# A change to a kernel

A Trainium2 kernel in raw Bass. Each change is traced through the code before it is run; then its result is given, and at the end why.

## The inputs

From the reference program:

~~~python
kernel_name = 'mk_metaformer_d1_conv_nchw384_0df0a3'
~~~

The reference program's inputs, by name, type and shape:

~~~text
x: float32 [8, 384, 32, 32]
L0_conv_qkv_w: float32 [384, 1152]
L0_conv_qkv_b: float32 [1152]
L0_conv_proj_w: float32 [384, 384]
L0_conv_proj_b: float32 [384]
L0_conv_mlp_w1: float32 [2, 192]
L0_conv_mlp_b1: float32 [192]
L0_conv_mlp_w2: float32 [192, 8]
L0_conv_mlp_b2: float32 [8]
L0_ffn_W1: float32 [1536, 384]
L0_ffn_b1: float32 [1536]
L0_ffn_W2: float32 [384, 1536]
L0_ffn_b2: float32 [384]
~~~

## The kernel

This version passes the check below. Parts that the changes do not touch are left out, as marked.

~~~python
from contextlib import ExitStack
import concourse.bass as bass
from concourse import mybir
F32 = mybir.dt.float32
F16 = mybir.dt.float16
BF16 = mybir.dt.bfloat16
I32 = mybir.dt.int32
ALU = mybir.AluOpType
ACT = mybir.ActivationFunctionType
AX_X = mybir.AxisListType.X
ABSMAX = bass.bass_isa.ReduceOp.absmax
P = 128
B, C, HT, WD = 8, 384, 32, 32
N = HT * WD
KC = C // P
HEADS = 8
D = C // HEADS
PAIRS = HEADS // 2
NT = N // P
RT = P // WD
HALF = 512
MLP = max(32, C // 2)
MH = MLP // 2
FF = 4 * C
FK = FF // P
QB, QEPS = 128.0, 1e-5
CLIP = QB - QEPS
GROUPS = 5
FB = (B // GROUPS) * GROUPS
G1, G2 = FF // GROUPS, C // GROUPS
WS = 16.0
SCALE = D ** -0.5 / (WS * WS)
CS = 2048.0
NR, ND, NDP = HT + NT * RT - RT, 2 * HT - 1, 2 * HT
Z = 6
RING = 3
MX_AT = [0, 3, 3, 3, 3, 3, 1, 0]
QK_ORDER = [0, 3, 1, 4, 2, 5]
PREPARE = {(0, 2): ("mean",), (0, 4): ("var",), (0, 6): ("rstd",),
# ... lines 40 to 65 left out
FIRST_MAX = [("m", PAIRS, hh, i) for hh in range(2) for i in range(NT)]
LN_TILES = [("mean",), ("var",), ("rstd",)]
QK_TILES = [("qk", t) for t in QK_ORDER]
V_TILES = [("v", t) for t in range(NT // 2)]
PROLOGUE = (QK_TILES[0:4] + FIRST_MAX[0:3] + QK_TILES[4:5] + FIRST_MAX[3:6] + QK_TILES[5:6] + FIRST_MAX[6:10]
# ... lines 71 to 74 left out
def image_tiles(prepare):
    return [t for t in image_steps(prepare) if t[0] not in ("pv", "sums")]
class Round:
    def __init__(self, names, before, times=1, own=()):
# ... lines 79 to 85 left out
        self.after = [a + times * u for a, u in zip(before, self.uses)]
        self.n = 0
    def at(self, n):
        self.n = n
        return self
    def count(self, tile):
        slot, c = self.place[tile]
        return slot, (c if isinstance(self.n, int) else self.n * self.uses[slot] + c)
def tile_waits(bufs, ready, free):
    def taken(eng, tile, r):
        slot, c = r.count(tile)
        eng.wait_ge(free[slot], c + 1)
        return bufs[slot], ready[slot]
    def filled(eng, tile, r):
        slot, c = r.count(tile)
        eng.wait_ge(ready[slot], c + 1)
        return bufs[slot], free[slot]
    def read(eng, tile, r, into=None):
        slot, c = r.count(tile)
        if into is None or r.place[into][0] != slot:
            eng.wait_ge(free[slot], c + 2)
    return taken, filled, read
def metaformer(nc, x, qkv_w, qkv_b, proj_w, proj_b, mlp_w1, mlp_b1, mlp_w2, mlp_b2, W1, b1, W2, b2, out):
    x_v = x.rearrange("b (k p) h w -> b p k (h w)", p=P)
    out_v = out.rearrange("b (k p) h w -> b p k (h w)", p=P)
    tab = nc.dram_tensor("tab", (HEADS, ND * NDP), F32, kind="Internal").ap()
    tabr = nc.dram_tensor("tabr", (HEADS, ND * NDP), BF16, kind="Internal").ap()
    win = nc.dram_tensor("win", (WD, HEADS, ND, WD), F32, kind="Internal").ap()
    winr = nc.dram_tensor("winr", (WD, HEADS, ND, WD), BF16, kind="Internal").ap()
    qk_d = nc.dram_tensor("qk_d", (B, 2, 2 * C, N), F16, kind="Internal").ap()
    with ExitStack() as top:
        def sbuf(ctx, name, shape, dt=F32):
            return ctx.enter_context(nc.sbuf_tensor(name, shape, dt))
        ident = sbuf(top, "ident", [P, P])
        mean_w = sbuf(top, "mean_w", [P, P])
        xn = sbuf(top, "xn", [P, 2, KC, N], F16)
        L = {
# ... lines 123 to 129 left out
        ring = [top.enter_context(nc.psum_tensor(f"ring{i}", [P, 2 * HALF], F32)) for i in range(RING)]
        acc = top.enter_context(nc.psum_tensor("acc", [P, 2 * HALF], F32))
        with ExitStack() as att:
            T = {
# ... lines 134 to 145 left out
        with ExitStack() as ffn:
            T = {
# ... lines 148 to 150 left out
                "b2s": sbuf(ffn, "b2s", [P, KC]),
            }
            with ExitStack() as ctx:
                setup_ffn(nc, ctx, sbuf, T, ident, mean_w, ring, acc, W1, b1, W2, b2)
            with ExitStack() as ctx:
                feed_forward(nc, ctx, sbuf, T, L, ident, mean_w, ring, acc, out_v)
def setup_attention(nc, ctx, sbuf, T, L, ident, mean_w, ring, acc, x_v, qkv_w, qkv_b, proj_w, proj_b,
                    mlp_w1, mlp_b1, mlp_w2, mlp_b2, tab, tabr):
    def sem(name):
        return ctx.enter_context(nc.semaphore(name))
    NG, PTS = 8, ND * NDP
    CH = PTS // NG
# ... lines 163 to 175 left out
        sem(n) for n in ("loads", "wp_in", "wload", "cst", "pads", "gridi", "grid_in", "gridf"))
# ... lines 177 to 179 left out
    S = {n: sem("s_" + n) for n in ("x_in", "xc_ready", "sq_ready", "summed", "rstd_ready", "xn_ready", "xh_ready",
                                    "xl_ready")}
    ready, free = ([None] * RING + [sem(f"s_{n}")] for n in ("ready", "free"))
    taken, filled, read = tile_waits([*ring, acc], ready, free)
    r = Round(LN_TILES, [0] * (RING + 1), 1, set(LN_TILES))
    LN_PE = {0: "mean", 3: "var", 4: "rstd"}
    LN_DVE = {0: "mean", 4: "var", 5: "rstd"}
    LN_ACT = {1: "mean", 4: "var", 6: "rstd"}
    W_AT = 2
    block = ctx.enter_context(nc.Block())
    @block.sync
    def _(sp):
        with nc.allow_non_contiguous_dma(reason="biases by partition"):
            sp.dma_start(w1s[:, :], mlp_w1).then_inc(loads, 16)
            sp.dma_start(b1c[:, :], mlp_b1.rearrange("(a p) -> p a", a=2)).then_inc(loads, 16)
            sp.dma_start(w2c[:, :, :], mlp_w2.rearrange("(a p) n -> p a n", a=2)).then_inc(loads, 16)
            sp.dma_start(b2c[:, :], mlp_b2.rearrange("(p a) -> p a", a=1)).then_inc(loads, 16)
            sp.dma_start(T["qkb"][:, :], qkv_b[0:2 * C].rearrange("(k p) -> p k", p=P)).then_inc(loads, 16)
            sp.dma_start(pb0[:, :], proj_b.rearrange("(k p) -> p k", p=P)).then_inc(loads, 16)
            sp.wait_ge(gridi, 2)
            sp.dma_start(grid[1:2, :], gx[:, :]).then_inc(grid_in, 16)
            sp.dma_start(xc[:, :, :], x_v[0]).then_inc(S["x_in"], 16)
            sp.dma_start(wtmp[:, :, :], qkv_w.rearrange("(k p) n -> p k n", p=P)).then_inc(wload, 16)
            sp.wait_ge(pads, 2)
            for t in range(2):
                sp.dma_start(T["wp"][64 * t:64 * t + D, :, :],
                             proj_w.rearrange("(p t d) n -> t d p n", t=2, d=D)[t]).then_inc(wp_in, 16)
                sp.dma_start(bv[64 * t:64 * t + D, :],
                             qkv_b[2 * C:3 * C].rearrange("(p t d) -> t d p", t=2, d=D)[t]).then_inc(wp_in, 16)
        sp.wait_ge(tabf, 2 * NG)
        sp.dma_start(tab, tab_s[:, :]).then_inc(tab_out, 16)
        sp.dma_start(tabr[:, 0:PTS - 1], tabr_s[:, 1:PTS]).then_inc(tab_out, 16)
        sp.wait_ge(tab_out, 32)
    @block.gpsimd
    def _(pool):
        nc.gpsimd.iota(grid[:, :], [[1, ND], [0, NDP]], base=-(HT - 1), channel_multiplier=0,
                       allow_small_or_imprecise_dtypes=True).then_inc(gridi, 1)
        nc.gpsimd.iota(gx[:, :], [[0, ND], [1, NDP]], base=-(WD - 1), channel_multiplier=0,
                       allow_small_or_imprecise_dtypes=True).then_inc(gridi, 1)
        nc.gpsimd.memset(T["wp"][:, :, :], 0.0).then_inc(pads, 1)
        nc.gpsimd.memset(bv[:, :], 0.0).then_inc(pads, 1)
        nc.gpsimd.memset(mean_w[:, :], 1.0 / C).then_inc(cst, 1)
        nc.gpsimd.memset(ident[:, :], 0.0).then_inc(cst, 1)
        pool.wait_ge(cst, 2)
        nc.gpsimd.affine_select(out=ident[:, :], in_=ident[:, :], compare_op=ALU.not_equal, fill=1.0, base=0,
                                pattern=[[-1, P]], channel_multiplier=1).then_inc(cst, 1)
        nc.gpsimd.memset(eps[:, 0:1], 1e-6).then_inc(cst, 1)
        nc.gpsimd.memset(eps[:, 1:2], 1e-5).then_inc(cst, 1)
        sum_tiles(nc, pool, 0, S, xc, sq)
        layernorm_pool(nc, pool, 0, S, sq, xc, xn)
    @block.scalar
    def _(act):
        act.sem_inc(free[RING], 1)
        act.wait_ge(cst, 5)
        act.wait_ge(loads, 16 * 6)
        for c in range(NG):
            act.wait_ge(hidp, c + 1)
            if c >= 2:
                act.wait_ge(tabp, c - 1)
            for a in range(2):
                nc.scalar.activation(hid[:, c % 2, a, :], ring[c % 2][0:MH, a * HALF:a * HALF + CH], ACT.Gelu,
                                     bias=b1c[:, a:a + 1]).then_inc(hidr, 1)
            if c in LN_ACT:
                layernorm_act(nc, act, LN_ACT[c], filled, read, 0, r, S, xc, sq, std, eps[:, 0:1], xn)
            if c == W_AT:
                act.wait_ge(wload, 16)
            if 0 <= c - W_AT < KC:
                k = c - W_AT
                nc.scalar.activation(T["wh"][:, k, :], wtmp[:, k, :], ACT.Copy, scale=WS).then_inc(wh_ready, 1)
    @block.tensor
    def _(pe):
        def first_layer(c):
            if c >= 2:
                pe.wait_ge(hidr, 2 * (c - 1))
            for a in range(2):
                last = nc.tensor.matmul(ring[c % 2][0:MH, a * HALF:a * HALF + CH], w1s[:, a * MH:(a + 1) * MH],
                                        grid[:, c * CH:(c + 1) * CH], start=True, stop=True)
            last.then_inc(hidp, 1)
        pe.wait_ge(cst, 5)
        pe.wait_ge(loads, 16 * 6)
        pe.wait_ge(gridf, 1)
        first_layer(0)
        for c in range(NG):
            if c + 1 < NG:
                first_layer(c + 1)
            pe.wait_ge(hidr, 2 * (c + 1))
            if c >= 2:
                pe.wait_ge(tabf, 2 * (c - 1))
            at = (c % 2) * HALF
            for a in range(2):
                last = nc.tensor.matmul(ring[2][0:HEADS, at:at + CH], w2c[:, a, :], hid[:, c % 2, a, :],
                                        start=a == 0, stop=a == 1)
            last.then_inc(tabp, 1)
            if c in LN_PE:
                layernorm_pe(nc, pe, LN_PE[c], taken, 0, r, S, sq, mean_w, ident, rstd)
        pe.wait_ge(wp_in, 16 * 4)
        pe.wait_ge(tabf, 2 * NG)
        for m in range(KC):
            for p in range(PAIRS):
                last = nc.tensor.matmul(ring[2][:, m:m + 1], T["wp"][:, p, m * P:(m + 1) * P], bv[:, p:p + 1],
                                        start=p == 0, stop=p == PAIRS - 1)
        last.then_inc(pbp, 1)
    @block.vector
    def _(dve):
        dve.wait_ge(gridi, 1)
        dve.wait_ge(grid_in, 16)
        nc.vector.tensor_scalar(grid[:, :], grid[:, :], 1.0 / (HT - 1), None, ALU.mult).then_inc(gridf, 1)
        dve.wait_ge(loads, 16 * 6)
        nc.vector.tensor_scalar(T["qkb"][:, :], T["qkb"][:, :], WS, None, ALU.mult).then_inc(wdone, 1)
        for c in range(NG):
            dve.wait_ge(tabp, c + 1)
            half = ring[2][0:HEADS, (c % 2) * HALF:(c % 2) * HALF + CH]
            nc.vector.tensor_scalar(tab_s[:, c * CH:(c + 1) * CH], half, b2c[:, 0:1], None, ALU.add).then_inc(tabf, 1)
            whole = tabr_s[:, :]
            turned = bass.AP(whole.tensor, whole.offset + PTS - 1 - c * CH, [list(whole.ap[0]), [-1, CH]])
            nc.vector.tensor_scalar(turned, half, b2c[:, 0:1], 1.0 / SCALE, ALU.add, ALU.mult).then_inc(tabf, 1)
            if c in LN_DVE:
                layernorm_dve(nc, dve, LN_DVE[c], filled, read, 0, r, S, xc, std, rstd, xc)
            if 0 <= c - W_AT < KC:
                k = c - W_AT
                dve.wait_ge(wh_ready, k + 1)
                nc.vector.scalar_tensor_tensor(out=T["wl"][:, k, :], in0=wtmp[:, k, :], scalar=WS,
                                               in1=T["wh"][:, k, :], op0=ALU.mult, op1=ALU.subtract)\
                    .then_inc(wdone, 1)
        dve.wait_ge(pbp, 1)
        nc.vector.tensor_tensor(T["pb"][:, :], ring[2][:, 0:KC], pb0[:, :], ALU.add).then_inc(wdone, 1)
def attention(nc, ctx, sbuf, T, L, ident, mean_w, ring, acc, x_v, out_v, tab, tabr, win, winr, qk_d):
    def sem(name):
        return ctx.enter_context(nc.semaphore(name))
    first = Round(PROLOGUE, [0] * RING)
# ... lines 310 to 327 left out
    free = [sem(f"free{i}") for i in range(RING)]
    taken, filled, read = tile_waits(ring, ready, free)
    names = ("consts", "x_in", "xc_ready", "sq_ready", "summed", "rstd_ready", "xn_ready", "xh_ready", "xl_ready", "win_out",
             "winr_out", "sh_ready", "res_in", "ur_in", "p_ready", "pv_done", "osb_ready", "stored",
             "step", "image")
    S = {n: sem(n) for n in names}
# ... lines 334 to 337 left out
    block = ctx.enter_context(nc.Block())
    QK_IN, NTILE = 16 * 6, PAIRS * NT * 2
    def tab_rows(t):
        return bass.AP(t.tensor, t.offset + WD - 1, [[ND * NDP, HEADS], [NDP, ND], [-1, WD], [1, WD]])
    def make_windows(sp, t, dst, out):
        sp.dma_start(dst.rearrange("c h a w -> h a c w"), tab_rows(t)).then_inc(S[out], 16)
    def load_bias(sp, p):
# ... lines 345 to 370 left out
    def max_rows(sp, p, r):
        read(sp, ("ct", p), r)
        for hh in range(2):
            sp.dma_start(q2[2 * D:2 * D + 1, p % 2, hh, :],
                         ct[hh * NT:(hh + 1) * NT, p % 2, :]).then_inc(max_in[p % 2], 16)
    @block.sync
    def _(sp):
        def image(b, r, prepare):
            sp.dma_start(xc[:, :, :], x_v[bass.ds(b + 1, 1)].squeeze(0) if prepare else out_v[0])\
                .then_inc(S["x_in"], 16)
            for kind, *at in image_steps(prepare):
                if kind == "qk":
                    store_block(sp, *at, b + 1, r)
                elif kind == "ct":
                    max_rows(sp, *at, r)
                    if at[0] + 1 < PAIRS or prepare:
                        load_window(sp, (at[0] + 1) % PAIRS)
                elif kind == "proj":
                    m, = at
                    read(sp, ("proj", m), r)
                    sp.dma_start(out_v[bass.ds(b, 1), :, m, :].squeeze(0), res[m]).then_inc(S["stored"], 16)
                elif kind == "s" and at[1:] == [1, NT - 1]:
                    p = at[0]
                    if p + 2 < PAIRS or prepare:
                        filled(sp, ("s", p, 1, NT - 1), r)
                        sp.sem_inc(S["image"], 1)
                        if p + 2 >= PAIRS:
                            for i in range(2):
                                sp.wait_ge(st_out[i], b * (32 * KC) + 32 * KC + (32 if p + 2 == PAIRS else 32 * KC))
                        load_pair(sp, (p + 2) % PAIRS, b + (p + 2) // PAIRS)
                    if p == PAIRS - 1:
                        sp.wait_ge(S["stored"], b * (16 * KC) + 1)
                        sp.sem_inc(S["image"], 1)
                        for m in range(KC):
                            sp.dma_start(res[m], x_v[bass.ds(b, 1), :, m, :].squeeze(0)).then_inc(S["res_in"], 16)
        sp.sem_inc(S["stored"], 1)
        make_windows(sp, tabr, winr, "winr_out")
        for n, (_, t) in enumerate(QK_TILES):
            store_block(sp, t, 0, first.at(0))
            if n == 1:
                for i in range(2):
                    sp.wait_ge(st_out[i], 32)
                load_pair(sp, 0, 0)
                sp.wait_ge(S["winr_out"], 16)
                load_window(sp, 0)
            if n == 3:
                make_windows(sp, tab, win, "win_out")
        for i in range(2):
            sp.wait_ge(st_out[i], 32 * KC)
        load_pair(sp, 1, 0)
        sp.wait_ge(S["win_out"], 16)
        load_bias(sp, 0)
        max_rows(sp, PAIRS, first.at(0))
        load_window(sp, 1)
        read(sp, V_TILES[-1], first.at(0))
        with sp.Fori(0, B - 1) as b:
            image(b, body.at(b), True)
        image(B - 1, final.at(0), False)
        sp.wait_ge(S["stored"], 16 * KC * B + 1)
    @block.gpsimd
    def _(pool):
        nc.gpsimd.memset(v[:, :, :, :], 1.0).then_inc(S["consts"], 1)
        pool.wait_ge(S["consts"], 1)
        nc.gpsimd.memset(kh[2 * D:P, :, :, :], CS).then_inc(S["consts"], 1)
        sum_tiles(nc, pool, 0, S, xc, sq)
        pool.wait_ge(S["win_out"], 16)
        for p in range(1, PAIRS):
            load_bias(pool, p)
        layernorm_pool(nc, pool, 0, S, sq, xc, xn)
        with pool.Fori(1, B) as b:
            sum_tiles(nc, pool, b, S, xc, sq)
            layernorm_pool(nc, pool, b, S, sq, xc, xn)
# ... lines 443 to 461 left out
        def max_transpose(p, r):
            buf, done = taken(pe, ("ct", p), r)
            read(pe, ("m", p, 1, NT - 1), r, ("ct", p))
            nc.tensor.transpose(buf[0:2 * NT, 0:P], cm[:, p % 2, :], ident[:, :]).then_inc(done, 1)
# ... lines 466 to 521 left out
        def image(b, r, prepare):
            for kind, *at in image_steps(prepare):
                if kind == "s":
                    p, hh, j = at
                    if (hh, j) == (0, 0):
                        pe.wait_ge(max_in[p % 2], b * 64 + 32 * (p // 2 + 1))
                    scores(p, hh, j, r)
                elif kind == "m":
                    p, hh, i = at
                    if (hh, i) == (0, 0):
                        pe.wait_ge(qk_in[p % 2], b * (2 * QK_IN) + QK_IN * (p // 2 + 1))
                    max_scores(p, hh, i, r)
                elif kind == "ct":
                    max_transpose(*at, r)
                elif kind == "pv":
                    values(*at, b)
                elif kind == "ot":
                    sums_transpose(*at, b, r)
                elif kind == "rb":
                    sums_broadcast(*at, r)
                elif kind == "qk":
                    project_qk(*at, r, b)
                elif kind == "v":
                    project_v(*at, r)
                elif kind == "proj":
                    project_out(*at, r)
                elif (kind,) in LN_TILES:
                    layernorm_pe(nc, pe, kind, taken, b, r, S, sq, mean_w, ident, rstd)
# ... lines 550 to 567 left out
    def _(act):
        def exps(p, hh, j, r):
            k = 2 * NT * p + 2 * j + hh
            read(act, ("s", p, hh, j), r)
            nc.scalar.activation(zp[:, k % Z, :], zp[:, k % Z, :], ACT.Exp).then_inc(S["p_ready"], 1)
        def max_evac(p, r):
            buf, done = filled(act, ("ct", p), r)
            nc.scalar.activation(ct[:, p % 2, :], buf[0:2 * NT, 0:P], ACT.Copy, scale=-1.0 / CS).then_inc(done, 1)
        def qk_high(t, im, r):
            buf, _ = filled(act, ("qk", t), r)
            n = QK_ORDER.index(t)
            if n >= 2:
                act.wait_ge(st_out[n % 2], im * (32 * KC) + 32 * (n // 2))
            nc.scalar.activation(st[:, n % 2, 0, :], buf[:, :], ACT.Identity, bias=qkb[:, t:t + 1])\
                .then_inc(S["sh_ready"], 1)
        def v_evac(t, r):
            buf, done = filled(act, ("v", t), r)
            for f in range(2):
                last = nc.scalar.activation(v[:, 2 * t + f, :, 0:D],
                                            buf[:, f * HALF:f * HALF + C].rearrange("p (h d) -> p h d", d=D),
                                            ACT.Copy, scale=1.0 / WS)
            last.then_inc(done, 1)
        def image(b, r, prepare):
            for kind, *at in image_steps(prepare):
                if kind == "s":
                    exps(*at, r)
                elif kind == "sums":
                    p, = at
                    act.wait_ge(S["pv_done"], b * NTILE + 2 * NT * (p + 1))
                    nc.scalar.activation(xo[:, p, :], acc[:, :], ACT.Copy).then_inc(S["osb_ready"], 1)
                elif kind == "ct":
                    max_evac(*at, r)
                elif kind == "qk":
                    if at[0] == QK_ORDER[0]:
                        act.wait_ge(S["stored"], b * (16 * KC) + 1)
                    qk_high(*at, b + 1, r)
                elif kind == "v":
                    v_evac(*at, r)
                elif (kind,) in LN_TILES:
                    layernorm_act(nc, act, kind, filled, read, b, r, S, xc, sq, std,
                                  eps[:, 0:1] if prepare else eps[:, 1:2], xn)
        for f in free:
            act.sem_inc(f, 1)
        r = first.at(0)
        for kind, *at in PROLOGUE:
            if kind == "qk":
                qk_high(*at, 0, r)
            elif kind == "v":
                act.wait_ge(S["consts"], 2)
                v_evac(*at, r)
            elif kind == "ct":
                max_evac(*at, r)
        with act.Fori(0, B - 1) as b:
            image(b, body.at(b), True)
        image(B - 1, final.at(0), False)
    @block.vector
    def _(dve):
# ... lines 625 to 641 left out
        def qk_low(t, im, r):
            n = QK_ORDER.index(t)
            dve.wait_ge(S["sh_ready"], im * (2 * KC) + n + 1)
            buf, done = filled(dve, ("qk", t), r)
            nc.vector.scalar_tensor_tensor(out=st[:, n % 2, 1, :], in0=buf[:, :], scalar=qkb[:, t:t + 1],
                                           in1=st[:, n % 2, 0, :], op0=ALU.add, op1=ALU.subtract).then_inc(done, 1)
        def sums_inverse(p, r):
            buf, done = filled(dve, ("ot", p), r)
            nc.vector.reciprocal(rc[:, :, :], buf[:, :].rearrange("p (i c) -> p i c", c=P)[:, :, D:D + 65:64])\
                .then_inc(done, 1)
        def normalise(p, r):
            buf, done = filled(dve, ("rb", p), r)
            nc.vector.tensor_tensor(xo[:, p, :], xo[:, p, :], buf[:, :], ALU.mult).then_inc(done, 1)
        def image(b, r, prepare):
            late = []
            for kind, *at in image_steps(prepare):
                if kind == "s":
                    if at[1:] == [0, 0]:
                        dve.wait_ge(bias_in[at[0]], 16 * RT)
                    softmax_in(*at, b, r)
                    for t in late:
                        qk_low(t, b + 1, r)
                    late = []
                elif kind == "m":
                    p, hh, i = at
                    if (hh, i) == (0, 0):
                        dve.wait_ge(S["ur_in"], b * (64 * PAIRS) + 64 * (p + 1))
                    row_max(p, hh, i, r)
                elif kind == "ot":
                    sums_inverse(*at, r)
                elif kind == "rb":
                    normalise(*at, r)
                elif kind == "qk":
                    late += at
                elif kind == "proj":
                    m, = at
                    if m == 0:
                        dve.wait_ge(S["res_in"], b * (16 * KC) + 16 * KC)
                    buf, done = filled(dve, ("proj", m), r)
                    nc.vector.scalar_tensor_tensor(out=res[m], in0=buf[:, :], scalar=pb[:, m:m + 1],
                                                   in1=res[m], op0=ALU.add, op1=ALU.add).then_inc(done, 1)
                elif (kind,) in LN_TILES:
                    layernorm_dve(nc, dve, kind, filled, read, b, r, S, xc, std, rstd, xc)
# ... lines 685 to 694 left out
        image(B - 1, final.at(0), False)
def layernorm_pe(nc, pe, kind, taken, im, r, S, sq, mean_w, ident, rstd):
    buf, done = taken(pe, (kind,), r)
    if kind == "mean":
# ... lines 699 to 715 left out
        buf, done = filled(act, ("var",), r)
# ... lines 717 to 729 left out
def layernorm_dve(nc, dve, kind, filled, read, im, r, S, x, std, rstd, xc, ks=range(KC)):
# ... lines 731 to 734 left out
    for k in ks:
        buf, done = filled(dve, (kind,), r)
        if kind == "mean":
            nc.vector.tensor_tensor(xc[:, k, :], x[:, k, :], buf[:, :], ALU.subtract)\
                .then_inc(S["xc_ready"] if k < KC - 1 else done, 1)
        else:
            if k == 0:
                dve.wait_ge(S["sq_ready"], im * KC + KC)
            nc.vector.tensor_tensor(xc[:, k, :], xc[:, k, :], buf[:, :], ALU.mult)\
                .then_inc(S["xn_ready"] if k < KC - 1 else done, 1)
def sum_tiles(nc, pool, im, S, x, sq):
    pool.wait_ge(S["x_in"], im * 16 + 16)
    for k in range(1, KC):
        if k > 1:
            pool.wait_ge(S["summed"], im * (2 * KC - 2) + k - 1)
        nc.gpsimd.tensor_tensor(sq[:, 0, :], x[:, 0, :] if k == 1 else sq[:, 0, :], x[:, k, :], ALU.add)\
            .then_inc(S["summed"], 1)
def layernorm_pool(nc, pool, im, S, sq, xc, xn):
    for k in range(1, KC):
        pool.wait_ge(S["sq_ready"], im * KC + k + 1)
        if k > 1:
            pool.wait_ge(S["summed"], im * (2 * KC - 2) + KC - 1 + k - 1)
        nc.gpsimd.tensor_tensor(sq[:, 0, :], sq[:, 0, :], sq[:, k, :], ALU.add).then_inc(S["summed"], 1)
    for k in range(KC):
        pool.wait_ge(S["xh_ready"], im * KC + k + 1)
        nc.gpsimd.tensor_tensor(xn[:, 1, k, :], xc[:, k, :], xn[:, 0, k, :], ALU.subtract).then_inc(S["xl_ready"], 1)
def setup_ffn(nc, ctx, sbuf, T, ident, mean_w, ring, acc, W1, b1, W2, b2):
    def sem(name):
        return ctx.enter_context(nc.semaphore(name))
    mats = ((W1, FK, C, G1, T["w1t"]), (W2, KC, FF, G2, T["w2t"]))
    w = [sbuf(ctx, f"w{i}", [P, m[1], m[2]]) for i, m in enumerate(mats)]
    sg = [sbuf(ctx, f"sg{i}", [P, m[1], m[2]], F16) for i, m in enumerate(mats)]
    mask = [sbuf(ctx, f"mask{i}", [P, m[1], GROUPS]) for i, m in enumerate(mats)]
    prod = [sbuf(ctx, f"prod{i}", [P, m[1], GROUPS]) for i, m in enumerate(mats)]
    rs = [sbuf(ctx, f"rs{i}", [P, m[1]]) for i, m in enumerate(mats)]
    gs = [sbuf(ctx, f"gs{i}", [P, GROUPS]) for i, m in enumerate(mats)]
    gm = [sbuf(ctx, f"gm{i}", [P, GROUPS]) for i, m in enumerate(mats)]
    rm = [sbuf(ctx, f"rm{i}", [P, m[1]]) for i, m in enumerate(mats)]
    live = [sbuf(ctx, f"live{i}", [P, m[1]]) for i, m in enumerate(mats)]
    idh = sbuf(ctx, "idh", [P, P], F16)
    w_in, b_in, masks, sums, group, chain, signs, tp, tc = (
        sem(n) for n in ("w_in", "b_in", "masks", "sums", "group", "chain", "signs", "tp", "tc"))
    block = ctx.enter_context(nc.Block())
    blocks = [(i, r, c) for i, m in enumerate(mats) for r in range(m[1]) for c in range(m[2] // P)]
    lots = [blocks[n:n + 4] for n in range(0, len(blocks), 4)]
    @block.sync
    def _(sp):
        for i, m in enumerate(mats):
            sp.dma_start(w[i][:, :, :], m[0].rearrange("(k p) n -> p k n", p=P)).then_inc(w_in, 16)
        with nc.allow_non_contiguous_dma(reason="biases by partition"):
            sp.dma_start(T["b1s"][:, :], b1.rearrange("(k p) -> p k", p=P)).then_inc(b_in, 16)
            sp.dma_start(T["b2s"][:, :], b2.rearrange("(k p) -> p k", p=P)).then_inc(b_in, 16)
        sp.wait_ge(b_in, 32)
    @block.gpsimd
    def _(pool):
        n = 0
        for i, m in enumerate(mats):
            nc.gpsimd.memset(mask[i][:, :, :], 1.0).then_inc(masks, 1)
            for base, mult in ((0, 1), (m[3] - 1, -1)):
                n += 1
                pool.wait_ge(masks, n)
                nc.gpsimd.affine_select(out=mask[i][:, :, :], in_=mask[i][:, :, :], compare_op=ALU.is_ge, fill=0.0,
                                        base=base, pattern=[[mult * P, m[1]], [-mult * m[3], GROUPS]],
                                        channel_multiplier=mult).then_inc(masks, 1)
            n += 1
    @block.scalar
    def _(act):
        nc.scalar.activation(idh[:, :], ident[:, :], ACT.Copy).then_inc(signs, 1)
        for i, m in enumerate(mats):
            act.wait_ge(chain, 6 * (i + 1))
            for r in range(m[1]):
                nc.scalar.activation(sg[i][:, r, :], w[i][:, r, :], ACT.Sign, bias=rm[i][:, r:r + 1]).then_inc(signs, 1)
    @block.vector
    def _(dve):
        dve.wait_ge(w_in, 32)
        dve.wait_ge(masks, 6)
        n = 0
        def link(ins):
            nonlocal n
            n += 1
            ins.then_inc(chain, 1)
            dve.wait_ge(chain, n)
        for i, m in enumerate(mats):
            link(nc.vector.tensor_reduce(out=rs[i][:, :], in_=w[i][:, :, :], axis=AX_X, op=ALU.add))
            link(nc.vector.tensor_tensor(prod[i][:, :, :], mask[i][:, :, :],
                                         rs[i][:, :].unsqueeze(2).to_broadcast([P, m[1], GROUPS]), ALU.mult))
            nc.vector.tensor_reduce(out=gs[i][:, :], in_=prod[i][:, :, :].rearrange("p k g -> p g k"), axis=AX_X,
                                    op=ALU.add).then_inc(sums, 1)
            dve.wait_ge(group, i + 1)
            link(nc.vector.tensor_scalar(gm[i][:, :], acc[:, HALF * i:HALF * i + GROUPS], -float(C) / (m[3] * m[2]),
                                         None, ALU.mult))
            link(nc.vector.tensor_tensor(prod[i][:, :, :], mask[i][:, :, :],
                                         gm[i][:, :].unsqueeze(1).to_broadcast([P, m[1], GROUPS]), ALU.mult))
            link(nc.vector.tensor_reduce(out=live[i][:, :], in_=mask[i][:, :, :], axis=AX_X, op=ALU.add))
            link(nc.vector.tensor_reduce(out=rm[i][:, :], in_=prod[i][:, :, :], axis=AX_X, op=ALU.add))
        done = 1
        for i, m in enumerate(mats):
            r = m[1] - 1
            done += m[1]
            dve.wait_ge(signs, done)
            nc.vector.tensor_scalar(sg[i][:, r, :], sg[i][:, r, :], live[i][:, r:r + 1], None, ALU.mult)\
                .then_inc(chain, 1)
        for q, lot in enumerate(lots):
            dve.wait_ge(tp, q + 1)
            for n, (i, r, c) in enumerate(lot):
                src = ring[q % RING][:, 0:HALF].bitcast(F16)[:, n * P:(n + 1) * P]
                last = nc.vector.tensor_copy(mats[i][4][:, c, r * P:(r + 1) * P], src)
            last.then_inc(tc, 1)
    @block.tensor
    def _(pe):
        for i in range(2):
            pe.wait_ge(sums, i + 1)
            nc.tensor.matmul(acc[:, HALF * i:HALF * i + GROUPS], mean_w[:, :], gs[i][:, :], start=True, stop=True)\
                .then_inc(group, 1)
        pe.wait_ge(signs, 1 + FK + KC)
        pe.wait_ge(chain, 14)
        for q, lot in enumerate(lots):
            if q >= RING:
                pe.wait_ge(tc, q - RING + 1)
            for n, (i, r, c) in enumerate(lot):
                last = nc.tensor.transpose(ring[q % RING][:, 0:HALF].bitcast(F16)[:, n * P:(n + 1) * P],
                                           sg[i][:, r, c * P:(c + 1) * P], idh[:, :])
            last.then_inc(tp, 1)
def feed_forward(nc, ctx, sbuf, T, L, ident, mean_w, ring, acc, out_v):
    def sem(name):
        return ctx.enter_context(nc.semaphore(name))
    own = set(LN_TILES)
    first = Round(F1_TILES, [0] * (RING + 1), 1, own)
    body = Round(F2_TILES + LN_TILES + F1_TILES, first.after, FB - 1, own)
    final = Round(F2_TILES, body.after, 1, own)
    w1t, w2t, b1s, b2s = (T[k] for k in ("w1t", "w2t", "b1s", "b2s"))
    NH = 4
    LN_PE = {0: "mean", 6: "var", 8: "rstd"}
    LN_ACT = {5: "mean", 7: "var", 10: "rstd"}
    LN_DVE = {2: ("mean", [0]), 3: ("mean", [1]), 4: ("mean", [2]), 6: ("var", []),
# ... lines 870 to 883 left out
    free = [sem(f"ffree{i}") for i in range(RING + 1)]
    taken, filled, read = tile_waits([*ring, acc], ready, free)
    names = ("t_in", "x_in", "xc_ready", "sq_ready", "summed", "rstd_ready", "xn_ready", "xh_ready", "xl_ready",
             "am_ready0", "am_ready1", "gam_ready0", "gam_ready1", "chain0", "chain1", "s_ready0", "s_ready1",
             "max0", "max1", "g_ready", "hh_ready", "hl_ready", "h_used", "clipped", "t_ready", "stored", "step",
             "image")
    S = {n: sem("f_" + n) for n in names}
    block = ctx.enter_context(nc.Block())
    assert FB % 2 == 1 and FB > 2
    def in_pairs(eng, image, last):
        with eng.Fori(0, FB - 1, 2) as b:
            for i in range(2):
                image(b + i, i, body.at(b + i), True)
        last(image)
    def final_image(image):
        image(FB - 1, (FB - 1) % 2, final.at(0), False)
    @block.sync
    def _(sp):
        def image(b, i, r, more):
            if more:
                sp.dma_start(t[:, 1 - i, :, :], out_v[bass.ds(b + 1, 1)].squeeze(0)).then_inc(S["x_in"], 16)
            sp.wait_ge(S["t_ready"], b * KC + KC)
            sp.dma_start(out_v[bass.ds(b, 1)].squeeze(0), t[:, i, :, :]).then_inc(S["stored"], 16)
            sp.wait_ge(S["stored"], b * 16 + 16)
            sp.sem_inc(S["image"], 1)
        sp.dma_start(t[:, 0, :, :], out_v[0]).then_inc(S["t_in"], 16)
        in_pairs(sp, image, final_image)
        sp.wait_ge(S["stored"], 16 * FB)
    @block.gpsimd
    def _(pool):
        def all_max(b, s):
            pool.wait_ge(S[f"am_ready{s}"], b + 1)
            pool.sem_inc(S["step"], 1)
            nc.gpsimd.partition_all_reduce(gam[:, s:s + 1], am1[:, s:s + 1], P, ABSMAX)\
                .then_inc(S[f"gam_ready{s}"], 1)
        with pool.Fori(0, FB - 1, 2) as b:
            for i in range(2):
                sum_tiles(nc, pool, b + i, S, t[:, 1 - i, :, :], sq)
                all_max(b + i, 0)
                layernorm_pool(nc, pool, b + i, S, sq, xc, xn)
                all_max(b + i, 1)
        all_max(FB - 1, 0)
        all_max(FB - 1, 1)
    @block.tensor
    def _(pe):
        def first_layer(r, b=None):
            for o in range(FK):
                buf, done = taken(pe, ("f1", o), r)
                for s in range(2):
                    if b is not None and o == 0:
                        pe.wait_ge(S["xl_ready" if s else "xh_ready"], b * KC + KC)
                    for f in range(2):
                        cols = slice(f * HALF, (f + 1) * HALF)
                        for k in range(KC):
                            last = nc.tensor.matmul(buf[:, cols], w1t[:, k, o * P:(o + 1) * P], xn[:, s, k, cols],
                                                    start=s == 0 and k == 0, stop=s == 1 and k == KC - 1)
                last.then_inc(done, 1)
        def image(b, i, r, more):
            for k in range(FK):
                if more and k in LN_PE:
                    layernorm_pe(nc, pe, LN_PE[k], taken, b, r, S, sq, mean_w, ident, rstd)
                if k == 0:
                    accs = [taken(pe, ("f2", m), r) for m in range(KC)]
                pe.wait_ge(S["hl_ready"], b * FK + k + 1)
                for m in range(KC):
                    for f in range(2):
                        cols = slice(f * HALF, (f + 1) * HALF)
                        for s in range(2):
                            last = nc.tensor.matmul(accs[m][0][:, cols], w2t[:, k, m * P:(m + 1) * P],
                                                    h[:, k % NH, s, cols], start=k == 0 and s == 0,
                                                    stop=k == FK - 1 and s == 1)
                    if k == FK - 1:
                        last.then_inc(accs[m][1], 1)
                if k < FK - 1:
                    last.then_inc(S["h_used"], 1)
            if more:
                first_layer(r, b)
        first_layer(first.at(0))
        in_pairs(pe, image, final_image)
    @block.scalar
    def _(act):
        def first_layer(r):
            for o in range(FK):
                buf, done = filled(act, ("f1", o), r)
                nc.scalar.activation(y[:, o, :], buf[:, :], ACT.Identity, bias=b1s[:, o:o + 1]).then_inc(done, 1)
        def image(b, i, r, more):
            act.wait_ge(S["s_ready0"], b + 1)
            for k in range(FK):
                nc.scalar.activation(y[:, k, :], y[:, k, :], ACT.Gelu, scale=sc[:, 0:1]).then_inc(S["g_ready"], 1)
                if more and k in LN_ACT:
                    layernorm_act(nc, act, LN_ACT[k], filled, read, b, r, S, xc, sq, std, eps[:, 1:2], xn)
            for m in range(KC):
                buf, done = filled(act, ("f2", m), r)
                nc.scalar.activation(y2[:, m, :], buf[:, :], ACT.Identity, bias=b2s[:, m:m + 1]).then_inc(done, 1)
            if more:
                first_layer(r)
        for f in free:
            act.sem_inc(f, 1)
        first_layer(first.at(0))
        in_pairs(act, image, final_image)
    @block.vector
    def _(dve):
        def largest(src, s, o):
            nc.vector.tensor_reduce(out=am[:, s, o:o + 1], in_=src, axis=AX_X, op=ALU.max,
                                    apply_absolute_value=True).then_inc(S[f"max{s}"], 1)
        def scale_of(b, s, n):
            dve.wait_ge(S[f"max{s}"], b * n + n)
            nc.vector.tensor_reduce(out=am1[:, s:s + 1], in_=am[:, s, 0:n], axis=AX_X, op=ALU.max)\
                .then_inc(S[f"am_ready{s}"], 1)
            dve.wait_ge(S[f"gam_ready{s}"], b + 1)
            nc.vector.tensor_scalar(ge[:, s:s + 1], gam[:, s:s + 1], QEPS, None, ALU.add).then_inc(S[f"chain{s}"], 1)
            dve.wait_ge(S[f"chain{s}"], b * 2 + 1)
            nc.vector.reciprocal(gr[:, s:s + 1], ge[:, s:s + 1]).then_inc(S[f"chain{s}"], 1)
            dve.wait_ge(S[f"chain{s}"], b * 2 + 2)
            nc.vector.tensor_scalar(sc[:, s:s + 1], gr[:, s:s + 1], QB, None, ALU.mult).then_inc(S[f"s_ready{s}"], 1)
        def first_layer(r, os):
            for o in os:
                read(dve, ("f1", o), r)
                largest(y[:, o, :], 0, o)
        def hidden(b, k):
            dve.wait_ge(S["g_ready"], b * FK + k + 1)
            if k >= NH:
                dve.wait_ge(S["h_used"], b * (FK - 1) + k - NH + 1)
            nc.vector.tensor_scalar(h[:, k % NH, 0, :], y[:, k, :], CLIP, None, ALU.min).then_inc(S["hh_ready"], 1)
            dve.wait_ge(S["hh_ready"], b * FK + k + 1)
            nc.vector.scalar_tensor_tensor(out=h[:, k % NH, 1, :], in0=y[:, k, :], scalar=CLIP,
                                           in1=h[:, k % NH, 0, :], op0=ALU.min, op1=ALU.subtract)\
                .then_inc(S["hl_ready"], 1)
        def image(b, i, r, more):
            for k in range(FK):
                hidden(b, k)
                if more and k in LN_DVE:
                    kind, ks = LN_DVE[k]
                    layernorm_dve(nc, dve, kind, filled, read, b, r, S, t[:, 1 - i, :, :], std, rstd, xc, ks)
            for m in range(KC):
                read(dve, ("f2", m), r)
                largest(y2[:, m, :], 1, m)
            scale_of(b, 1, KC)
            dve.wait_ge(S["s_ready1"], b + 1)
            for m in range(KC):
                nc.vector.tensor_scalar(y2[:, m, :], y2[:, m, :], sc[:, 1:2], CLIP, ALU.mult, ALU.min)\
                    .then_inc(S["clipped"], 1)
            for m in range(KC):
                dve.wait_ge(S["clipped"], b * KC + m + 1)
                nc.vector.scalar_tensor_tensor(out=t[:, i, m, :], in0=y2[:, m, :], scalar=-CLIP, in1=t[:, i, m, :],
                                               op0=ALU.max, op1=ALU.add).then_inc(S["t_ready"], 1)
            if more:
                first_layer(r, range(FK))
                scale_of(b + 1, 0, FK)
        first_layer(first.at(0), range(FK))
        scale_of(0, 0, FK)
        dve.wait_ge(S["t_in"], 16)
        in_pairs(dve, image, final_image)
_INS = ["x", "L0_conv_qkv_w", "L0_conv_qkv_b", "L0_conv_proj_w", "L0_conv_proj_b", "L0_conv_mlp_w1",
        "L0_conv_mlp_b1", "L0_conv_mlp_w2", "L0_conv_mlp_b2", "L0_ffn_W1", "L0_ffn_b1", "L0_ffn_W2", "L0_ffn_b2"]
_OUTS = [((B, C, HT, WD), "float32")]
def kernel(**inputs):
# ... lines 1041 to 1046 left out
    for name in _INS:
        a = _np.ascontiguousarray(inputs[name])
        arrays[f"in_{name}_dram"] = a
        args.append(nc.dram_tensor(f"in_{name}_dram", a.shape, _mybir.dt.from_np(a.dtype), kind="ExternalInput").ap())
    for i, (shape, dtype) in enumerate(_OUTS):
        dt = _mybir.dt.from_np(_np.dtype(dtype))
        args.append(nc.dram_tensor(f"out_{i}_dram", shape, dt, kind="ExternalOutput").ap())
# ... lines 1054 to 1058 left out
~~~

## The check

Each version is built for the chip and then run in the instruction-level simulator with its race detector on. The run must end, and the outputs must be finite and agree with the reference within bounds. A version can fail by a data race, a semaphore race, a deadlock, NaN or inf, wrong values, a read of memory that it has not written, or a refusal by the build. The simulator fills memory that was never written with NaN and refuses most reads of bytes that still belong to an earlier tile.

## Change 1, to the kernel above

~~~diff
--- before.py
+++ after.py
@@ -151,9 +151,7 @@
                 "b2s": sbuf(ffn, "b2s", [P, KC]),
             }
             with ExitStack() as ctx:
-                setup_ffn(nc, ctx, sbuf, T, ident, mean_w, ring, acc, W1, b1, W2, b2)
-            with ExitStack() as ctx:
-                feed_forward(nc, ctx, sbuf, T, L, ident, mean_w, ring, acc, out_v)
+                feed_forward(nc, ctx, sbuf, T, L, ident, mean_w, ring, acc, W1, b1, W2, b2, out_v)
 def setup_attention(nc, ctx, sbuf, T, L, ident, mean_w, ring, acc, x_v, qkv_w, qkv_b, proj_w, proj_b,
                     mlp_w1, mlp_b1, mlp_w2, mlp_b2, tab, tabr):
     def sem(name):
@@ -758,11 +756,10 @@
     for k in range(KC):
         pool.wait_ge(S["xh_ready"], im * KC + k + 1)
         nc.gpsimd.tensor_tensor(xn[:, 1, k, :], xc[:, k, :], xn[:, 0, k, :], ALU.subtract).then_inc(S["xl_ready"], 1)
-def setup_ffn(nc, ctx, sbuf, T, ident, mean_w, ring, acc, W1, b1, W2, b2):
-    def sem(name):
-        return ctx.enter_context(nc.semaphore(name))
+def binary_weights(nc, ctx, sbuf, sem, T, rooms, ident, mean_w, acc, W1, b1, W2, b2):
+    LOT = 6
     mats = ((W1, FK, C, G1, T["w1t"]), (W2, KC, FF, G2, T["w2t"]))
-    w = [sbuf(ctx, f"w{i}", [P, m[1], m[2]]) for i, m in enumerate(mats)]
+    w = [room[:, 0:m[1] * m[2]].rearrange("p (k n) -> p k n", n=m[2]) for room, m in zip(rooms, mats)]
     sg = [sbuf(ctx, f"sg{i}", [P, m[1], m[2]], F16) for i, m in enumerate(mats)]
     mask = [sbuf(ctx, f"mask{i}", [P, m[1], GROUPS]) for i, m in enumerate(mats)]
     prod = [sbuf(ctx, f"prod{i}", [P, m[1], GROUPS]) for i, m in enumerate(mats)]
@@ -772,21 +769,18 @@
     rm = [sbuf(ctx, f"rm{i}", [P, m[1]]) for i, m in enumerate(mats)]
     live = [sbuf(ctx, f"live{i}", [P, m[1]]) for i, m in enumerate(mats)]
     idh = sbuf(ctx, "idh", [P, P], F16)
-    w_in, b_in, masks, sums, group, chain, signs, tp, tc = (
-        sem(n) for n in ("w_in", "b_in", "masks", "sums", "group", "chain", "signs", "tp", "tc"))
-    block = ctx.enter_context(nc.Block())
-    blocks = [(i, r, c) for i, m in enumerate(mats) for r in range(m[1]) for c in range(m[2] // P)]
-    lots = [blocks[n:n + 4] for n in range(0, len(blocks), 4)]
-    @block.sync
-    def _(sp):
+    w_in = [sem(f"w{i}_in") for i in range(2)]
+    masks, sums, group, chain, signs, zeroed, tp, tc = (
+        sem(n) for n in ("masks", "sums", "group", "chain", "signs", "zeroed", "tp", "tc"))
+    lots = [[(0, r + n, c) for n in range(LOT)] for r in range(0, FK, LOT) for c in range(KC)]
+    lots += [[(1, r, c + n) for n in range(LOT // KC) for r in range(KC)] for c in range(0, FK, LOT // KC)]
+    def load(sp):
         for i, m in enumerate(mats):
-            sp.dma_start(w[i][:, :, :], m[0].rearrange("(k p) n -> p k n", p=P)).then_inc(w_in, 16)
+            sp.dma_start(w[i], m[0].rearrange("(k p) n -> p k n", p=P)).then_inc(w_in[i], 16)
         with nc.allow_non_contiguous_dma(reason="biases by partition"):
-            sp.dma_start(T["b1s"][:, :], b1.rearrange("(k p) -> p k", p=P)).then_inc(b_in, 16)
-            sp.dma_start(T["b2s"][:, :], b2.rearrange("(k p) -> p k", p=P)).then_inc(b_in, 16)
-        sp.wait_ge(b_in, 32)
-    @block.gpsimd
-    def _(pool):
+            sp.dma_start(T["b1s"][:, :], b1.rearrange("(k p) -> p k", p=P)).then_inc(T["b_in"], 16)
+            sp.dma_start(T["b2s"][:, :], b2.rearrange("(k p) -> p k", p=P)).then_inc(T["b_in"], 16)
+    def group_masks(pool):
         n = 0
         for i, m in enumerate(mats):
             nc.gpsimd.memset(mask[i][:, :, :], 1.0).then_inc(masks, 1)
@@ -797,16 +791,13 @@
                                         base=base, pattern=[[mult * P, m[1]], [-mult * m[3], GROUPS]],
                                         channel_multiplier=mult).then_inc(masks, 1)
             n += 1
-    @block.scalar
-    def _(act):
+    def take_signs(act):
         nc.scalar.activation(idh[:, :], ident[:, :], ACT.Copy).then_inc(signs, 1)
         for i, m in enumerate(mats):
             act.wait_ge(chain, 6 * (i + 1))
             for r in range(m[1]):
                 nc.scalar.activation(sg[i][:, r, :], w[i][:, r, :], ACT.Sign, bias=rm[i][:, r:r + 1]).then_inc(signs, 1)
-    @block.vector
-    def _(dve):
-        dve.wait_ge(w_in, 32)
+    def row_means(dve):
         dve.wait_ge(masks, 6)
         n = 0
         def link(ins):
@@ -815,47 +806,55 @@
             ins.then_inc(chain, 1)
             dve.wait_ge(chain, n)
         for i, m in enumerate(mats):
-            link(nc.vector.tensor_reduce(out=rs[i][:, :], in_=w[i][:, :, :], axis=AX_X, op=ALU.add))
+            dve.wait_ge(w_in[i], 16)
+            link(nc.vector.tensor_reduce(out=rs[i][:, :], in_=w[i], axis=AX_X, op=ALU.add))
             link(nc.vector.tensor_tensor(prod[i][:, :, :], mask[i][:, :, :],
                                          rs[i][:, :].unsqueeze(2).to_broadcast([P, m[1], GROUPS]), ALU.mult))
             nc.vector.tensor_reduce(out=gs[i][:, :], in_=prod[i][:, :, :].rearrange("p k g -> p g k"), axis=AX_X,
                                     op=ALU.add).then_inc(sums, 1)
             dve.wait_ge(group, i + 1)
-            link(nc.vector.tensor_scalar(gm[i][:, :], acc[:, HALF * i:HALF * i + GROUPS], -float(C) / (m[3] * m[2]),
-                                         None, ALU.mult))
+            link(nc.vector.tensor_scalar(gm[i][:, :], group_sum(i), -float(C) / (m[3] * m[2]), None, ALU.mult))
             link(nc.vector.tensor_tensor(prod[i][:, :, :], mask[i][:, :, :],
                                          gm[i][:, :].unsqueeze(1).to_broadcast([P, m[1], GROUPS]), ALU.mult))
             link(nc.vector.tensor_reduce(out=live[i][:, :], in_=mask[i][:, :, :], axis=AX_X, op=ALU.add))
             link(nc.vector.tensor_reduce(out=rm[i][:, :], in_=prod[i][:, :, :], axis=AX_X, op=ALU.add))
-        done = 1
-        for i, m in enumerate(mats):
-            r = m[1] - 1
-            done += m[1]
-            dve.wait_ge(signs, done)
-            nc.vector.tensor_scalar(sg[i][:, r, :], sg[i][:, r, :], live[i][:, r:r + 1], None, ALU.mult)\
-                .then_inc(chain, 1)
-        for q, lot in enumerate(lots):
-            dve.wait_ge(tp, q + 1)
-            for n, (i, r, c) in enumerate(lot):
-                src = ring[q % RING][:, 0:HALF].bitcast(F16)[:, n * P:(n + 1) * P]
-                last = nc.vector.tensor_copy(mats[i][4][:, c, r * P:(r + 1) * P], src)
-            last.then_inc(tc, 1)
-    @block.tensor
-    def _(pe):
+    def group_sum(i):
+        at = HALF * i + LOT * P // 2
+        return acc[:, at:at + GROUPS]
+    def group_sums(pe):
         for i in range(2):
             pe.wait_ge(sums, i + 1)
-            nc.tensor.matmul(acc[:, HALF * i:HALF * i + GROUPS], mean_w[:, :], gs[i][:, :], start=True, stop=True)\
-                .then_inc(group, 1)
-        pe.wait_ge(signs, 1 + FK + KC)
-        pe.wait_ge(chain, 14)
-        for q, lot in enumerate(lots):
-            if q >= RING:
-                pe.wait_ge(tc, q - RING + 1)
-            for n, (i, r, c) in enumerate(lot):
-                last = nc.tensor.transpose(ring[q % RING][:, 0:HALF].bitcast(F16)[:, n * P:(n + 1) * P],
-                                           sg[i][:, r, c * P:(c + 1) * P], idh[:, :])
-            last.then_inc(tp, 1)
-def feed_forward(nc, ctx, sbuf, T, L, ident, mean_w, ring, acc, out_v):
+            nc.tensor.matmul(group_sum(i), mean_w[:, :], gs[i][:, :], start=True, stop=True).then_inc(group, 1)
+    def bank(q):
+        at = (q % 2) * HALF
+        return acc[:, at:at + HALF].bitcast(F16)
+    def zero_rows(dve, i):
+        r = mats[i][1] - 1
+        dve.wait_ge(signs, 1 + FK + i * KC)
+        nc.vector.tensor_scalar(sg[i][:, r, :], sg[i][:, r, :], live[i][:, r:r + 1], None, ALU.mult)\
+            .then_inc(zeroed, 1)
+    def turn_lot(pe, q):
+        if q >= 2:
+            pe.wait_ge(tc, q - 1)
+        for n, (i, r, c) in enumerate(lots[q]):
+            if n == 0:
+                pe.wait_ge(signs, 1 + i * FK + max(t[1] for t in lots[q]) + 1)
+                if r + LOT == FK or i == 1:
+                    pe.wait_ge(zeroed, i + 1)
+            last = nc.tensor.transpose(bank(q)[:, n * P:(n + 1) * P], sg[i][:, r, c * P:(c + 1) * P], idh[:, :])
+        last.then_inc(tp, 1)
+    def copy_lot(dve, q):
+        i, r, c = lots[q][0]
+        dve.wait_ge(tp, q + 1)
+        dst = T["w1t"][:, c, r * P:(r + LOT) * P] if i == 0 else T["w2t"][:, c:c + LOT // KC, :]\
+            .rearrange("p c n -> p (c n)")
+        nc.vector.tensor_copy(dst, bank(q)[:, 0:LOT * P]).then_inc(tc, 1)
+    def turned(pe, n):
+        pe.wait_ge(tc, n)
+    first = sum(lot[0][0] == 0 for lot in lots)
+    return (first, len(lots), load, group_masks, take_signs, row_means, group_sums, zero_rows, turn_lot, copy_lot,
+            turned)
+def feed_forward(nc, ctx, sbuf, T, L, ident, mean_w, ring, acc, W1, b1, W2, b2, out_v):
     def sem(name):
         return ctx.enter_context(nc.semaphore(name))
     own = set(LN_TILES)
@@ -888,6 +887,11 @@
              "max0", "max1", "g_ready", "hh_ready", "hl_ready", "h_used", "clipped", "t_ready", "stored", "step",
              "image")
     S = {n: sem("f_" + n) for n in names}
+    T["b_in"] = sem("b_in")
+    flat = y[:, :, :].rearrange("p k n -> p (k n)")
+    (FIRST_LOTS, LOTS, load_weights, group_masks, take_signs, row_means, group_sums, zero_rows, turn_lot, copy_lot,
+     turned) = binary_weights(nc, ctx, sbuf, sem, T, (flat[:, 0:FK * N // 2], flat[:, FK * N // 2:]), ident, mean_w,
+                              acc, W1, b1, W2, b2)
     block = ctx.enter_context(nc.Block())
     assert FB % 2 == 1 and FB > 2
     def in_pairs(eng, image, last):
@@ -906,6 +910,7 @@
             sp.dma_start(out_v[bass.ds(b, 1)].squeeze(0), t[:, i, :, :]).then_inc(S["stored"], 16)
             sp.wait_ge(S["stored"], b * 16 + 16)
             sp.sem_inc(S["image"], 1)
+        load_weights(sp)
         sp.dma_start(t[:, 0, :, :], out_v[0]).then_inc(S["t_in"], 16)
         in_pairs(sp, image, final_image)
         sp.wait_ge(S["stored"], 16 * FB)
@@ -916,6 +921,7 @@
             pool.sem_inc(S["step"], 1)
             nc.gpsimd.partition_all_reduce(gam[:, s:s + 1], am1[:, s:s + 1], P, ABSMAX)\
                 .then_inc(S[f"gam_ready{s}"], 1)
+        group_masks(pool)
         with pool.Fori(0, FB - 1, 2) as b:
             for i in range(2):
                 sum_tiles(nc, pool, b + i, S, t[:, 1 - i, :, :], sq)
@@ -938,6 +944,8 @@
                             last = nc.tensor.matmul(buf[:, cols], w1t[:, k, o * P:(o + 1) * P], xn[:, s, k, cols],
                                                     start=s == 0 and k == 0, stop=s == 1 and k == KC - 1)
                 last.then_inc(done, 1)
+                if b is None and FIRST_LOTS + o < LOTS:
+                    turn_lot(pe, FIRST_LOTS + o)
         def image(b, i, r, more):
             for k in range(FK):
                 if more and k in LN_PE:
@@ -958,7 +966,12 @@
                     last.then_inc(S["h_used"], 1)
             if more:
                 first_layer(r, b)
+        group_sums(pe)
+        for q in range(FIRST_LOTS):
+            turn_lot(pe, q)
+        turned(pe, FIRST_LOTS)
         first_layer(first.at(0))
+        turned(pe, LOTS)
         in_pairs(pe, image, final_image)
     @block.scalar
     def _(act):
@@ -979,6 +992,8 @@
                 first_layer(r)
         for f in free:
             act.sem_inc(f, 1)
+        take_signs(act)
+        act.wait_ge(T["b_in"], 32)
         first_layer(first.at(0))
         in_pairs(act, image, final_image)
     @block.vector
@@ -996,10 +1011,12 @@
             nc.vector.reciprocal(gr[:, s:s + 1], ge[:, s:s + 1]).then_inc(S[f"chain{s}"], 1)
             dve.wait_ge(S[f"chain{s}"], b * 2 + 2)
             nc.vector.tensor_scalar(sc[:, s:s + 1], gr[:, s:s + 1], QB, None, ALU.mult).then_inc(S[f"s_ready{s}"], 1)
-        def first_layer(r, os):
-            for o in os:
+        def first_layer(r, lots=False):
+            for o in range(FK):
                 read(dve, ("f1", o), r)
                 largest(y[:, o, :], 0, o)
+                if lots and FIRST_LOTS + o < LOTS:
+                    copy_lot(dve, FIRST_LOTS + o)
         def hidden(b, k):
             dve.wait_ge(S["g_ready"], b * FK + k + 1)
             if k >= NH:
@@ -1028,9 +1045,14 @@
                 nc.vector.scalar_tensor_tensor(out=t[:, i, m, :], in0=y2[:, m, :], scalar=-CLIP, in1=t[:, i, m, :],
                                                op0=ALU.max, op1=ALU.add).then_inc(S["t_ready"], 1)
             if more:
-                first_layer(r, range(FK))
+                first_layer(r)
                 scale_of(b + 1, 0, FK)
-        first_layer(first.at(0), range(FK))
+        row_means(dve)
+        zero_rows(dve, 0)
+        for q in range(FIRST_LOTS):
+            copy_lot(dve, q)
+        zero_rows(dve, 1)
+        first_layer(first.at(0), True)
         scale_of(0, 0, FK)
         dve.wait_ge(S["t_in"], 16)
         in_pairs(dve, image, final_image)
~~~

### Trace

1. The hunks, in order.
- `metaformer`: `setup_ffn` and its context go. `feed_forward` takes `W1, b1, W2, b2`.
- `binary_weights`: `LOT = 6`. `w` becomes views of `rooms`. `w_in` splits in two, `b_in` moves to `T`, and `zeroed` is new. `lots` are rebuilt.
- The engine blocks become the functions `load`, `group_masks`, `take_signs` and `row_means`.
- `group_sum(i)` moves to column `HALF * i + 384` of `acc`. Transposes move from `ring` to the two halves of `acc`.
- `zero_rows`, `turn_lot`, `copy_lot` and `turned` are new.
- `feed_forward`: `flat` views `y`, and calls are added on all five queues. The second six lots are interleaved with the first `first_layer`.

2. Do the weight views fit in `y`? `flat` has 12 * 1024 = 12288 columns and each room 6144. Each matrix needs 12 * 384 = 3 * 1536 = 4608. `w[0]` covers `y[:, 0]` to half of `y[:, 4]`; `w[1]` covers columns 6144 to 10751, which is `y[:, 6]` to half of `y[:, 10]`. The declaration of `y` is left out. The size fits its printed use, `y[:, o, :]` over N columns for FK values of o.

3. Can ACT write `y` while weights are still being read?
- `w[0]`: f1 tile 0 on PE comes after `turned(pe, FIRST_LOTS)`. Lots 3 to 5 need `signs` 13, so all twelve rows of `w[0]` have been read. ACT waits in `filled` for that tile.
- `w[1]`: `y[:, 6]` needs f1 tile 6, issued after lot 6, which waits for `signs` 1 + 12 + 2 + 1 = 16.
- The DVE reductions precede `chain` 6 and 12, on which ACT waits before the signs. The DMAs precede those through `w_in[i]`. Closed.

4. Do the lots land in the right places? `lots` has 2 * 3 = 6 for the first matrix and 6 for the second, so `FIRST_LOTS` is 6 and `LOTS` is 12.
- Lot 0 is rows 0 to 5, c 0, copied to `w1t[:, 0, 0:768]`. Lot 5 is rows 6 to 11, c 2, copied to `w1t[:, 2, 768:1536]`.
- Lot 6 is c 0 with r 0, 1, 2, then c 1. Its target `w2t[:, 0:2, :]` flattened has 2 * 384 = 768 columns in that order. Lot 11 takes c 10 and 11.
- A lot is 768 fp16, or 1536 bytes, within one 2 KiB bank. Output and input are both F16. Closed.

5. Deadlock? `row_means` needs `group` 1 and 2, which PE gives after `sums`. `take_signs` needs only `chain` 6 and 12.
- `zero_rows(dve, 0)` needs `signs` 13. Lots 0 and 1 need `signs` 7, lot 2 needs `tc` 1, and lots 3 to 5 need `zeroed` 1. DVE copies lots 0 to 5, then does `zero_rows(dve, 1)` at `signs` 16.
- Lot 6 needs `tc` 5, `signs` 16 and `zeroed` 2.
- Lot 8 needs `tc` 7. That is the copy of lot 6, which follows `read` of f1 tile 0, already sent to ACT. Lot 11 needs `tc` 10, the copy of lot 9 after f1 tile 3, and PE has issued tile 5 by then. No cycle.

6. First writers and removed waits.
- `idh` is `signs` 1, included in every sign wait. `live` is written under `link`, then used by the same queue.
- The biases are covered by `act.wait_ge(T["b_in"], 32)`; both DMAs must complete to give 32, so it does not act on a partial count.
- `w1t` is complete at `tc` 6 before the first f1 matmul, and `w2t` at `tc` 12 before `in_pairs`.
- LN tiles in `acc` start only after `turned(pe, LOTS)`, so every copy out of `acc` is done.

7. Space. The first new long-lived buffers are the two `sg`, 2 * 9216 bytes, plus masks, small vectors and a 256-byte `idh`. The two F32 `w` buffers are gone. The full total cannot be formed, because the `feed_forward` declarations are left out.

8. Are the group sums safe in `acc`? `group_sum(1)` is columns 896 to 900, in the second bank of `acc`. Odd lots write fp32 columns 512 to 895 of that same bank. The bytes are disjoint. But the Trainium skill's PSUM page says two engines may not touch one bank and quadrant at once, even at different addresses, and that ordering must go by bank and quadrant. Both accesses cover all 128 partitions. What orders them?

9. Bank 0 first. DVE reads `group_sum(0)` in link 3. Lot 0 waits for `signs` 7, whose signs follow `act.wait_ge(chain, 6)`. Ordered.

10. Bank 1. PE does the i = 1 matmul after `sums` 2 and raises `group` to 2. DVE waits for `group` 2, then reads `group_sum(1)`, and that read is link 9.
- PE meanwhile goes on to lot 0, then lot 1 in `bank(1)`. For q = 1 the test `if q >= 2` gives no `tc` wait.
- Its sign wait is 1 + 0 + 5 + 1 = 7. That implies `chain` 6, not 9. `r + LOT == FK` is 6 == 12, false, so there is no `zeroed` wait.
- Six first-matrix signs can finish while DVE still reduces `w[1]`, so value 7 may already stand when the group matmul ends. Only lot 0's six transposes then separate the group matmul from lot 1, and they carry no wait on DVE.
- Hence the transposes of lot 1 and the DVE read of columns 896 to 900 share a bank with nothing ordering them. Lot 3, the next in that bank, is safe through `zeroed` 1, which follows `row_means`.

11. Could the old text have had this? There every transpose waited for `pe.wait_ge(chain, 14)` and used `ring`; that wait is gone. Values survive, since clearing written-bits does not change data, so a wrong value is not the expected symptom.

12. Weighing. Weight aliasing, lot order, counts and progress all close. One fault stays open: lot 1 against the DVE read of `group_sum(1)` in the second bank of `acc`, unordered on every schedule, though its bytes are disjoint and the timing may keep the two apart. If the detector orders PSUM by bank, it should report a data race there; if only by bytes or actual overlap, the version would pass. The forecast is a PSUM bank conflict, with real doubt.

Verdict before the run: it fails with a data race (chance of passing: 45 in 100).

### Result

The version failed with a data race.

~~~text
PsumBankConflict: PSUM bank conflict (core 0): DVE READ(acc) and the earlier PE WRITE(acc) both use PSUM bank 7, partitions 0-31, and nothing orders them: the earlier instruction is PE instruction #6748 and engine DVE is only synchronized with PE instructions through #6736.
Prior Instruction I-4904 :  PE Matmult out=[dt.float16@acc_set+1664:[[2048, 128], [1, 128]]] in=[dt.float16@idh_set:[[128, 128], [1, 128]], dt.float16@sg0_set+2048:[[4608, 128], [1, 128]]] start_tensor_calc=True stop_tensor_calc=True is_transpose=True tile_size=(128, 128) tile_position=(0, 0)  update:S[tp]++1
Current Instruction I-6374 : DVE TensorScalarPtr wait:S[group]>=2 out=[dt.float32@gm1_set:[[5, 128], [1, 5]]] in=[dt.float32@acc_set+896:[[1024, 128], [1, 5]], -0.003289473684210526] op0=AluOpType.mult reverse0=False op1=AluOpType.bypass reverse1=False apply_transpose=False is_tensor_scalar_addr=False is_scalar_tensor_tensor=False is_tensor_tensor_scan=False negate_second_output=False  update:S[chain]++1
~~~

## Trying a fix

Step 10 found this fault. PE write I-4904 at `acc_set+1664`, reading `sg0_set+2048` (row 5, c 1), is lot 1's last transpose; DVE read I-6374 at `acc_set+896`, link 9, shares bank 7. A repair must make lot 1 wait for `chain` 9.

~~~diff
--- before.py
+++ after.py
@@ -835,4 +835,6 @@
             .then_inc(zeroed, 1)
     def turn_lot(pe, q):
+        if q == 1:
+            pe.wait_ge(chain, 9)
         if q >= 2:
             pe.wait_ge(tc, q - 1)
~~~

Link 9 is the read of `group_sum(1)`, so `chain` 9 completes it before lot 1 writes that bank. DVE reaches it needing only `group` 2, which PE raised before lot 0, so no cycle forms. Increments 10 to 12 follow the DVE wait for 9, so the new wait has no semaphore race. Bank 0 is covered by `chain` 6 through `signs` 7. The remaining risk is a fault that this stop hid in the later lots, the reuse of `y` or the values; it looks small. Chance of passing: 87 in 100.

The patched version passed the check.

The run confirms that ordering lot 1 after `chain` 9 is enough for the check, and that no later fault was hidden; the patched version was not run on a chip. The patch cures the fault. It gives up lot 1's overlap with link 9 alone: `group_sums` waits for `sums` 2, which follows link 8, so no lot overlapped links 7 and 8 before the patch either. Lot 0 stays free. A wait at the end of `group_sums` would also hold lot 0. "needing only `group` 2" is false: DVE also needs `masks` 6, both `w_in` and `group` 1. "A repair must make lot 1 wait for `chain` 9" is too strong: the second sum could instead lie in a bank of `ring[0]`, which PE first writes after `tc` 6, whose copies DVE makes after `row_means`. That form was not run.

## Why change 1 failed

The deciding rule, from the message and the skill's PSUM page, is that accesses of two engines are ordered by bank and quadrant, not by bytes. Before the change every transpose waited at `pe.wait_ge(chain, 14)` and wrote `ring`, while the group sums lay in `acc`.

On a chip an overlap raises `PSUM_COLLISION` and mostly corrupts the read (not run).

The trace in hindsight. Steps 8 and 10 decided it and hold.

Step 11's "so a wrong value is not the expected symptom" fits the run, which reported a race and no wrong value, but its "Values survive" does not hold for an overlap on a chip: the skill's PSUM page says colliding readers mostly get wrong data, even at disjoint columns. The written-bits argument does not cover a collision.

The result settles step 12's open doubt: the detector orders PSUM by bank and quadrant, with no need for shared bytes. Step 7 formed no total, since declarations are left out; the build did accept the failing version's space. Step 2 leaned on the left-out declaration of `y`. The patched version keeps the space and the views of `y` as they were, and it passed.

To carry over. When a small result is moved into spare columns of a PSUM bank that another engine's later work will fill, check that the read is ordered, one way or the other, against each of that engine's writes to the bank and quadrant, not merely against its writes to the same bytes. Where one late wait is split into finer ones, recount what each finer wait still implies.
